# A change to a kernel

A Trainium2 kernel in Tile for eight cores. Each change is traced through the code before it is run; then its result is given, and at the end why.

## The inputs

From the reference program:

~~~python
kernel_name = 'mk_adj_preln_d4_adj_r2_5a9217'
~~~

The reference program's inputs, by name, type and shape, before any split over the cores:

~~~text
x: bfloat16 [2048, 128]
adj: bfloat16 [2048, 2048]
L0_gnn_weight: bfloat16 [128, 128]
L0_gnn_att_weight: bfloat16 [4, 64]
L2_gnn_W: bfloat16 [3, 128, 128]
L3_gnn_W: bfloat16 [128, 128]
L3_gnn_a: bfloat16 [1, 256]
~~~

## The kernel

This version passes the check below. Lines that stand in the diff are not repeated here, as marked.

~~~python
from concourse import mybir
import concourse.bass as bass
from concourse.masks import make_identity
BF = mybir.dt.bfloat16
F32 = mybir.dt.float32
OP = mybir.AluOpType
ACTF = mybir.ActivationFunctionType
AX = mybir.AxisListType
# ... lines 9 to 18 stand in the diff
    nc = tc.nc
    x, adj = ins["x"], ins["adj"]
    out = outs[0]
    PE, DVE, ACT = mybir.EngineType.PE, mybir.EngineType.DVE, mybir.EngineType.Activation
    with tc.sbuf_pool(name="sb", bufs=1) as sb, tc.sbuf_pool(name="wk", bufs=2) as wk, \
            tc.psum_pool(name="ps", bufs=1) as ps, tc.manual_schedule(engines={PE, DVE, ACT}):
        def psbig():
            return ps.tile([128, 2, 512], F32, name="pbig", tag="big", bufs=2)
        def psmm(shape, dt=F32):
            return ps.tile(shape, dt, name="pmm", tag="mm", bufs=2)
        def behind(ld, trig):
            tc.add_manual_dep(ld.ins, trig.ins.name, mybir.DependencyInfo(mybir.DependencyClass.Sync, mybir.DependencyReason.DATA),
# ... lines 31 to 41 stand in the diff
        arv = adj[bass.ds(pid * 256, 256), :].rearrange("(p t) j -> p t j", t=2)
# ... lines 43 to 53 stand in the diff
        ident = sb.tile([128, 128], BF, name="ident")
# ... lines 55 to 81 stand in the diff
                (recv,) = cc.sems
# ... lines 83 to 101 stand in the diff
        nc.gpsimd.tensor_tensor(out=tmp[:], in0=wext[:, 0:128].rearrange("p (h o) -> p h o", h=4).unsqueeze(1).to_broadcast([128, 2, 4, 32]),
                                in1=attb[:].rearrange("p h s o -> p s h o"), op=OP.mult)
        st = wk.tile([128, 2, 6], F32, name="st")
        mv = wk.tile([128, 2, 2], F32, name="mv")
        ls = wk.tile([128, 2], F32, name="ls")
        rs = wk.tile([128, 2], F32, name="rs")
        xc = wk.tile([128, 2, 128], F32, name="xc")
        for t in range(2):
            nc.vector.bn_stats(out=st[:, t], in_=xb[:, t])
        for t in range(2):
            nc.vector.bn_aggr(out=mv[:, t], in_=st[:, t])
        nc.scalar.activation(ls[:], mv[:, :, 1], ACTF.Ln, bias=epst[:, 0:1])
# ... lines 114 to 193 stand in the diff
            pbs[R] = psbig()
            for t in range(2):
                nc.tensor.matmul(pbs[R][:, t], mrow[:, t, R * 256 + 1:(R + 1) * 256:2], diag[:, t].rearrange("p h i -> p (h i)"),
                                 start=True, stop=True, skip_group_check=True)
        def relu(R):
            ea = wk.tile([128, 4, 2, 128], BF, name="ea", bufs=3)
            eas[R] = ea
            for h in range(4):
                src = pbs[R][:, :, h * 128:(h + 1) * 128]
                if h == 3 and R in DHELP:
                    nc.vector.tensor_scalar(out=ea[:, h], in0=src, scalar1=gn[:, R, h:h + 1], scalar2=0.0, op0=OP.add, op1=OP.max)
# ... lines 205 to 227 stand in the diff
                             start=first[t], stop=False, skip_group_check=True)
            first[t] = False
        def attC(R, t, last=False):
            for h in range(4):
# ... lines 232 to 297 stand in the diff
        acol = sb.tile([128, 8, 2, 256], BF, name="acol")
        acv = adj[:, bass.ds(pid * 256, 256)].rearrange("(r p t) i -> p r t i", r=8, t=2)
        for r in range(8):
            behind(nc.sync.dma_start(out=acol[:, r], in_=acv[:, r]), trigb)
        w2 = sb.tile([128, 3, 128], BF, name="w2")
        behind(nc.sync.dma_start(out=w2[:], in_=ins["L2_gnn_W"][:, :, :].rearrange("k o c -> o k c")), trigb)
        w3 = sb.tile([128, 128], BF, name="w3")
        behind(nc.sync.dma_start(out=w3[:], in_=ins["L3_gnn_W"][:, :]), trigb)
        a3 = sb.tile([128, 2, 128], BF, name="a3")
        behind(nc.sync.dma_start(out=a3[:].rearrange("p s o -> p (s o)"), in_=ins["L3_gnn_a"][:, :].to_broadcast([128, 256])), trigb)
        x1 = sb.tile([128, 2, 128], F32, name="x1")
# ... lines 309 to 399 stand in the diff
        for t in range(2):
# ... lines 401 to 450 stand in the diff
                                 start=(c == 0 and j % 2 == 0), stop=(c == 15), skip_group_check=True)
        pY = ps.tile([128, 2, 128], F32, name="pY", tag="acc1")
        a3ts = {}
        def finish(R, pn, js):
            lo, n = js[0] * 256, len(js) * 256
            sl = slice(lo, lo + n)
            if R not in a3ts:
                a3ts[R] = wk.tile([128, 512], BF, name="a3t")
            sq = wk.tile([128, 512], F32, name="sq")
            nc.scalar.activation(sq[:, sl], pn, ACTF.Square)
            nc.scalar.activation(sq[:, sl], sq[:, sl], ACTF.Ln, bias=epst[:, 1:2])
            rc = wk.tile([128, 512], BF, name="rc")
            nc.scalar.activation(rc[:, sl], sq[:, sl], ACTF.Exp, scale=-1.0)
            dT = wk.tile([128, 2, 256], BF, name="dT")
            for tj in js:
                nc.vector.tensor_scalar(out=dT[:, tj], in0=qr3[:], scalar1=sc(R, 2, tj), scalar2=1.0, op0=OP.mult, op1=OP.max)
            dn = wk.tile([128, 512], BF, name="dn")
            nc.vector.tensor_tensor(out=dn[:, sl], in0=pn, in1=dT[:].rearrange("p a b -> p (a b)")[:, sl], op=OP.mult)
            nc.vector.tensor_tensor(out=a3ts[R][:, sl], in0=dn[:, sl], in1=rc[:, sl], op=OP.mult)
        def ymm(R, js):
            for tj in js:
                for t in range(2):
                    nc.tensor.matmul(pY[:, t], a3ts[R][:, tj * 256 + t * 128:tj * 256 + (t + 1) * 128],
                                     evx[:, R, tj * 128:(tj + 1) * 128],
                                     start=(R == 0 and tj == 0 and t == 0), stop=(R == 7 and tj == 1), skip_group_check=True)
        pns = {}
        for R in range(4, 8):
            pn = psmm([128, 2, 256])
            pns[R] = pn
            for tj in range(2):
                for c in range(16):
                    nc.tensor.matmul(pn[:, tj], den3[c][:, R, tj * 128:(tj + 1) * 128], at[:, c // 2, c % 2],
                                     start=(c == 0 and tj == 0), stop=(c == 15), skip_group_check=True)
                if R == 4 and tj == 0:
                    finish(0, g1[0][:, 0], (0, 1))
                if R == 4 and tj == 1:
                    finish(1, g1[0][:, 1], (0, 1))
                    ymm(0, (0, 1))
                if R == 5 and tj == 0:
                    finish(2, g1[1][:, 0], (0, 1))
                    ymm(1, (0, 1))
                if R == 5 and tj == 1:
                    finish(3, g1[1][:, 1], (0, 1))
                    ymm(2, (0, 1))
                if R == 6 and tj == 0:
                    finish(4, pns[4][:].rearrange("p a b -> p (a b)"), (0, 1))
                    ymm(3, (0, 1))
                if R == 6 and tj == 1:
                    finish(5, pns[5][:].rearrange("p a b -> p (a b)"), (0, 1))
                    ymm(4, (0, 1))
                if R == 7 and tj == 0:
                    finish(6, pns[6][:].rearrange("p a b -> p (a b)"), (0, 1))
                    finish(7, pn[:, 0], (0,))
                    ymm(5, (0, 1))
        ymm(6, (0, 1))
        finish(7, pn[:, 1], (1,))
        ymm(7, (0,))
# ... lines 508 to 527 stand in the diff
~~~

## The check

Each version is built for the chip and then run in the instruction-level simulator with its race detector on. The run must end, and the outputs must be finite and agree with the reference within bounds. A version can fail by a data race, a semaphore race, a deadlock, NaN or inf, wrong values, a read of memory that it has not written, or a refusal by the build. The simulator fills memory that was never written with NaN and refuses most reads of bytes that still belong to an earlier tile. Tile gives a tile its slot at its first write; tiles of one tag take their slots in the order in which the code first writes them, while other ready work may be reordered; a deadlock over slots is found when the kernel is built. The race detector takes semaphore waits and drains, with what follows from them, as order. Queue order serves between TensorE's matmuls and transposes, except in the row-tile case below; on another engine it does not order a compute instruction's write after an earlier compute instruction's read, whatever the distance. It also counts as data races, when nothing orders them, two engines on one PSUM bank and 32-partition quadrant, reads included; two matmuls from different row tiles of one tiling mode into one bank and quadrant; and two Pool instructions in which different Q7 cores both read or both write the same 16 partitions, the cores being counted from each operand's start partition. A wait on an engine's compute instruction covers its earlier compute instructions. Most reads of SBUF or PSUM bytes last written under another tensor's name are refused, padding included.

## Change 1, to the kernel above

~~~diff
--- before.py
+++ after.py
@@ -9,10 +9,11 @@
 GROUPS = [list(range(8))]
 H = 4
 EPS = 1e-5
-NW0, NW1, NW2A, NW2, NW3, NW4A, NW4, NW5A, NW5 = 6, 3, 3, 6, 9, 3, 6, 3, 8
-DHELP = (1, 3, 5, 7)
+NWS, NW3, NW4, NW5A, NW5 = 8, 4, 6, 3, 5
+DHELP = (1, 5, 7)
 POOLR = (0, 2, 4, 6)
 LIM = 40.0
+TINY = 1e-30
 def input_shard_spec():
     return {"x": (("core_a", "core_b", "hbm"), None)}
 def kernel(tc, ins, outs):
@@ -31,11 +32,11 @@
                               reason="load behind the send")
         xb = sb.tile([128, 2, 128], BF, name="xb")
         nc.sync.dma_start(out=xb[:], in_=x[:, :].rearrange("(p t) f -> p t f", t=2))
+        attb = sb.tile([128, 4, 2, 32], BF, name="attb")
+        nc.sync.dma_start(out=attb[:].rearrange("p h s o -> p (h s o)"),
+                          in_=ins["L0_gnn_att_weight"][:, :].rearrange("(u h) o -> u (h o)", u=1).to_broadcast([128, 256]))
         wext = sb.tile([128, 136], BF, name="wext")
         nc.scalar.dma_start(out=wext[:, 0:128], in_=ins["L0_gnn_weight"][:, :])
-        attb = sb.tile([128, 4, 2, 32], BF, name="attb")
-        nc.scalar.dma_start(out=attb[:].rearrange("p h s o -> p (h s o)"),
-                            in_=ins["L0_gnn_att_weight"][:, :].rearrange("(u h) o -> u (h o)", u=1).to_broadcast([128, 256]))
         nc.scalar.preload_act_table_set("natural_log_exp_and_others")
         pid = nc.sync.partition_id()
         arow = sb.tile([128, 2, 2048], BF, name="arow")
@@ -43,11 +44,16 @@
         for q in range(2):
             for t in range(2):
                 nc.sync.dma_start(out=arow[:, t, q * 1024:(q + 1) * 1024], in_=arv[:, t, q * 1024:(q + 1) * 1024])
+        wz = sb.tile([128, 512], BF, name="wz")
+        nc.vector.memset(wz[:], 0.0)
         epst = sb.tile([128, 2], F32, name="epst")
         nc.vector.memset(epst[:, 0:1], EPS)
         nc.vector.memset(epst[:, 1:2], 1e-30)
         ones = sb.tile([128, 128], BF, name="ones")
         nc.vector.memset(ones[:], 1.0)
+        tinyb = sb.tile([128, 4, 33], BF, name="tinyb")
+        nc.vector.memset(tinyb[:], 0.0)
+        nc.vector.memset(tinyb[:, :, 32], TINY / 128)
         evbf = sb.tile([128, 8 * 396 + 64], BF, name="evb")
         nc.vector.memset(evbf[:, 8 * 396:], 0.0)
         evb = evbf[:, 0:8 * 396].rearrange("p (r f) -> p r f", r=8)
@@ -55,27 +61,34 @@
         make_identity(nc, ident[:])
         identf = sb.tile([128, 128], F32, name="identf")
         make_identity(nc, identf[:])
-        def ln_a(src, t, st, mv):
-            nc.vector.bn_stats(out=st[:, t], in_=src[:, t])
-            nc.vector.bn_aggr(out=mv[:, t], in_=st[:, t])
-        def ln_tiles(src, dst, ts):
+        def after(a, b):
+            tc.add_manual_dep(a.ins, b.ins.name, mybir.DependencyInfo(mybir.DependencyClass.NoSync, mybir.DependencyReason.SCHED_ONLY),
+                              reason="queue order")
+        def ln2(pre, src, dst):
             st = wk.tile([128, 2, 6], F32, name="st")
             mv = wk.tile([128, 2, 2], F32, name="mv")
             ls = wk.tile([128, 2], F32, name="ls")
             rs = wk.tile([128, 2], F32, name="rs")
             xc = wk.tile([128, 2, 128], F32, name="xc")
-            lo, hi = ts[0], ts[-1] + 1
-            for t in ts:
-                nc.vector.bn_stats(out=st[:, t], in_=src[:, t])
-            for t in ts:
-                nc.vector.bn_aggr(out=mv[:, t], in_=st[:, t])
-            nc.scalar.activation(ls[:, lo:hi], mv[:, lo:hi, 1], ACTF.Ln, bias=epst[:, 0:1])
-            nc.scalar.activation(rs[:, lo:hi], ls[:, lo:hi], ACTF.Exp, scale=-0.5)
-            for t in ts:
-                nc.vector.tensor_scalar(out=xc[:, t], in0=src[:, t], scalar1=mv[:, t, 0:1], scalar2=0.0,
-                                        op0=OP.subtract, op1=OP.max)
-            for t in ts:
+            def sub(t):
+                nc.vector.tensor_scalar(out=xc[:, t], in0=src[:, t], scalar1=mv[:, t, 0:1], scalar2=0.0, op0=OP.subtract, op1=OP.max)
+            def scale(t):
                 nc.vector.tensor_scalar_mul(dst[:, t], xc[:, t], rs[:, t:t + 1])
+            def rstd(t):
+                nc.scalar.activation(ls[:, t:t + 1], mv[:, t, 1:2], ACTF.Ln, bias=epst[:, 0:1])
+                nc.scalar.activation(rs[:, t:t + 1], ls[:, t:t + 1], ACTF.Exp, scale=-0.5)
+            pre(0)
+            nc.vector.bn_stats(out=st[:, 0], in_=src[:, 0])
+            nc.vector.bn_aggr(out=mv[:, 0], in_=st[:, 0])
+            rstd(0)
+            sub(0)
+            pre(1)
+            nc.vector.bn_stats(out=st[:, 1], in_=src[:, 1])
+            scale(0)
+            nc.vector.bn_aggr(out=mv[:, 1], in_=st[:, 1])
+            rstd(1)
+            sub(1)
+            scale(1)
         def allgather(every, mine):
             m = mine if len(mine.shape) == 2 else mine.rearrange("p a b -> p (a b)")
             with tc.collective(replica_groups=GROUPS, shared_outs=[every], sems=1) as cc:
@@ -83,19 +96,19 @@
                 inc = cc.remote_dma_broadcast_einops(every, m, remote_sem=recv, repeat="R p f -> S p R f")
                 cc.wait_inc(recv, inc, acquire=[every])
                 return cc.last_trigger
-        def transpose2(src, dst):
-            pt = psmm([128, 2, 128], BF)
-            for t in range(2):
-                nc.tensor.transpose(pt[:, t], src[:, t], ident[:])
-            nc.vector.tensor_copy(dst[:], pt[:])
+        def allgather2(every, mine):
+            with tc.collective(replica_groups=GROUPS, shared_outs=every, sems=2) as cc:
+                incs = [cc.remote_dma_broadcast_einops(e, m, remote_sem=s, repeat="R p f -> S p R f")
+                        for e, m, s in zip(every, mine, cc.sems)]
+                for e, s, inc in zip(every, cc.sems, incs):
+                    cc.wait_inc(s, inc, acquire=[e])
+                return cc.last_trigger
         def warm(n, src=None):
             pw_ = psbig()
             for _ in range(n):
-                nc.tensor.matmul(pw_[:, 0], ident[:], at[:, 0].rearrange("p a b -> p (a b)") if src is None else src, start=True, stop=True,
-                                 skip_group_check=True)
-        def after(a, b):
-            tc.add_manual_dep(a.ins, b.ins.name, mybir.DependencyInfo(mybir.DependencyClass.NoSync, mybir.DependencyReason.SCHED_ONLY),
-                              reason="queue order")
+                nc.tensor.matmul(pw_[:, 0], ident[:] if src is None else ones[:], at[:, 0].rearrange("p a b -> p (a b)") if src is None else src,
+                                 start=True, stop=True, skip_group_check=True)
+        warm(NWS, wz[:])
         h0 = sb.tile([128, 2, 128], BF, name="h0")
         wa = sb.tile([128, 2, 4], F32, name="wa")
         tmp = wk.tile([128, 2, 4, 32], F32, name="watmp", bufs=1)
@@ -114,80 +127,89 @@
         nc.scalar.activation(rs[:], ls[:], ACTF.Exp, scale=-0.5)
         for t in range(2):
             nc.vector.tensor_scalar(out=xc[:, t], in0=xb[:, t], scalar1=mv[:, t, 0:1], scalar2=0.0, op0=OP.subtract, op1=OP.max)
+        for t in range(2):
+            nc.vector.tensor_scalar_mul(h0[:, t], xc[:, t], rs[:, t:t + 1])
         nc.vector.tensor_reduce(out=wa[:], in_=tmp[:], axis=AX.X, op=OP.add)
-        for t in range(2):
-            nc.vector.tensor_scalar_mul(h0[:, t], xc[:, t], rs[:, t:t + 1])
         nc.vector.tensor_copy(wext[:, 128:136], wa[:].rearrange("p s h -> p (s h)"))
         mrow = sb.tile([128, 2, 2048], BF, name="mrow")
-        mdeg = sb.tile([128, 2, 2], F32, name="mdeg")
         def mask_rows(q, t):
             nc.vector.tensor_scalar(out=mrow[:, t, q * 1024:(q + 1) * 1024], in0=arow[:, t, q * 1024:(q + 1) * 1024],
-                                    scalar1=0.0, scalar2=0.0, op0=OP.is_gt, op1=OP.add, accum_out=mdeg[:, t, q:q + 1])
+                                    scalar1=0.0, scalar2=None, op0=OP.is_gt)
+        mt = sb.tile([128, 8, 2, 256], BF, name="mt")
+        colps = {}
+        def cols_t(srct, q):
+            pt = psmm([128, 2, 2, 256], BF)
+            colps[q] = pt
+            for rr in range(2):
+                for tj in range(2):
+                    for t in range(2):
+                        nc.tensor.transpose(pt[:, rr, tj, t * 128:(t + 1) * 128],
+                                            srct[:, t, (2 * q + rr) * 256 + tj:(2 * q + rr + 1) * 256:2], ident[:])
+        def cols_e(dst, q, act):
+            if act:
+                nc.scalar.copy(dst[:, 2 * q:2 * q + 2], colps[q][:])
+            else:
+                nc.vector.tensor_copy(dst[:, 2 * q:2 * q + 2], colps[q][:])
         paya = sb.tile([128, 18], F32, name="paya")
+        pcl = paya[:, 2:18].rearrange("p (t h) -> p t h", t=2)
         h0T = sb.tile([128, 2, 128], BF, name="h0T")
         pt0 = psmm([128, 2, 128], BF)
         for t in range(2):
             nc.tensor.transpose(pt0[:, t], h0[:, t], ident[:])
-        nc.scalar.activation(h0T[:], pt0[:], ACTF.Copy, accum_out=paya[:, 9:10])
-        pwh = psmm([128, 2, 136])
+        nc.scalar.activation(h0T[:], pt0[:], ACTF.Copy, accum_out=paya[:, 0:1])
+        pwh = ps.tile([128, 2, 136], F32, name="pwh", tag="acc1")
         for t in range(2):
             nc.tensor.matmul(pwh[:, t], h0T[:, t], wext[:], start=(t == 0), stop=(t == 1), skip_group_check=True)
         mask_rows(0, 0)
-        pcl = sb.tile([128, 2, 8], F32, name="pcl")
-        nc.vector.tensor_scalar(out=pcl[:], in0=pwh[:, :, 128:136], scalar1=LIM, scalar2=-LIM, op0=OP.min, op1=OP.max)
-        nc.vector.tensor_copy(paya[:, 10:18].rearrange("p (t h) -> p t h", t=2), pcl[:, :, 4:8])
-        nc.vector.tensor_copy(paya[:, 0:8].rearrange("p (t h) -> p t h", t=2), pwh[:, :, 132:136])
-        nc.vector.tensor_reduce(out=paya[:, 8:9], in_=pwh[:, :, 128:136], axis=AX.XY, op=OP.max, apply_absolute_value=True)
+        nc.vector.tensor_scalar(out=pcl, in0=pwh[:, :, 128:136], scalar1=LIM, scalar2=-LIM, op0=OP.min, op1=OP.max)
+        nc.vector.tensor_reduce(out=paya[:, 1:2], in_=pwh[:, :, 128:136], axis=AX.XY, op=OP.max, apply_absolute_value=True)
         eva = sb.tile([128, 8, 18], F32, name="eva")
-        allgather(eva[:], paya[:])
         payb = sb.tile([128, 396], BF, name="payb")
         payD = payb[:, 0:264].rearrange("p (t h o) -> p t h o", t=2, h=4)
         payC = payb[:, 264:396].rearrange("p (h o) -> p h o", h=4)
         ec = sb.tile([128, 3, 4], F32, name="ec")
         rf = sb.tile([128, 2, 4], F32, name="rf")
-        nc.scalar.activation(ec[:, 0:2], pcl[:, :, 4:8], ACTF.Exp, scale=0.2)
-        nc.scalar.activation(ec[:, 2], pcl[:, 1, 4:8], ACTF.Exp)
-        nc.scalar.activation(rf[:], pcl[:, :, 0:4], ACTF.Exp, scale=0.8)
-        nc.scalar.copy(payD[:, :, :, 32], ec[:, 0:2])
-        nc.scalar.copy(payC[:, :, 32], ec[:, 2])
-        whv = pwh[:, :, 0:128].rearrange("p t (h o) -> p t h o", h=4)
+        diag = sb.tile([128, 2, 4, 128], BF, name="diag")
+        with tc.collective(replica_groups=GROUPS, shared_outs=[eva[:], evb], sems=2) as cc:
+            ra, rb = cc.sems
+            ia = cc.remote_dma_broadcast_einops(eva[:], paya[:], remote_sem=ra, repeat="R p f -> S p R f")
+            nc.scalar.activation(ec[:, 0:2], pcl[:, :, 4:8], ACTF.Exp, scale=0.2)
+            nc.scalar.activation(ec[:, 2], pcl[:, 1, 4:8], ACTF.Exp)
+            nc.scalar.activation(rf[:], pcl[:, :, 0:4], ACTF.Exp, scale=0.8)
+            nc.scalar.copy(payD[:, :, :, 32], ec[:, 0:2])
+            nc.scalar.copy(payC[:, :, 32], ec[:, 2])
+            whv = pwh[:, :, 0:128].rearrange("p t (h o) -> p t h o", h=4)
+            nc.vector.tensor_tensor(out=payD[:, :, :, 0:32], in0=whv, in1=ec[:, 0:2].unsqueeze(3).to_broadcast([128, 2, 4, 32]), op=OP.mult)
+            nc.vector.tensor_tensor(out=payC[:, :, 0:32], in0=whv[:, 1], in1=ec[:, 2].unsqueeze(2).to_broadcast([128, 4, 32]), op=OP.mult)
+            for h in range(4):
+                nc.vector.tensor_scalar_mul(diag[:, 0, h], ident[:], rf[:, 0, h:h + 1])
+            ib = cc.remote_dma_broadcast_einops(evb, payb[:], remote_sem=rb, repeat="R p f -> S p R f")
+            trigb = cc.last_trigger
+            dgi = nc.gpsimd.affine_select(out=diag[:, 1], in_=rf[:, 1].unsqueeze(2).to_broadcast([128, 4, 128]), compare_op=OP.is_equal,
+                                          fill=0.0, base=0, pattern=[[0, 4], [-1, 128]], channel_multiplier=1)
+            after(dgi, trigb)
+            cc.wait_inc(ra, ia, acquire=[eva[:]])
+            cc.wait_inc(rb, ib, acquire=[evb])
+        mask_rows(0, 1)
+        cols_t(mrow, 0)
+        cols_e(mt, 0, False)
+        payw = sb.tile([128, 136], F32, name="payw")
+        nc.scalar.copy(payw[:, 0:128].bitcast(BF).rearrange("p (t f) -> p t f", t=2), pwh[:, :, 0:128])
+        nc.scalar.copy(payw[:, 128:136].rearrange("p (t h) -> p t h", t=2), pwh[:, :, 132:136])
         praw = sb.tile([128, 2, 4], F32, name="praw")
-        nc.vector.tensor_copy(praw[:], pwh[:, :, 128:132])
-        nc.vector.tensor_tensor(out=payD[:, :, :, 0:32], in0=whv, in1=ec[:, 0:2].unsqueeze(3).to_broadcast([128, 2, 4, 32]), op=OP.mult)
-        nc.vector.tensor_tensor(out=payC[:, :, 0:32], in0=whv[:, 1], in1=ec[:, 2].unsqueeze(2).to_broadcast([128, 4, 32]), op=OP.mult)
-        trigb = allgather(evb, payb[:])
-        payw = sb.tile([128, 2, 128], BF, name="payw")
-        nc.scalar.copy(payw[:], pwh[:, :, 0:128])
-        diag = sb.tile([128, 2, 4, 128], BF, name="diag")
+        nc.scalar.copy(praw[:], pwh[:, :, 128:132])
         rrow = sb.tile([128, 4, 256], BF, name="rrow")
-        for t in range(2):
-            for h in range(4):
-                if t == 0:
-                    nc.vector.tensor_scalar_mul(diag[:, t, h], ident[:], rf[:, t, h:h + 1])
-                else:
-                    nc.scalar.mul(diag[:, t, h], ident[:], rf[:, t, h:h + 1])
-        mask_rows(0, 1)
-        for t in range(2):
-            prr = ps.tile([128, 4, 128], F32, name="prr", tag=f"acc{t}")
-            nc.tensor.matmul(prr[:].rearrange("p h i -> p (h i)"), ones[:], diag[:, t].rearrange("p h i -> p (h i)"), start=True, stop=True)
-            nc.scalar.copy(rrow[:, :, t * 128:(t + 1) * 128], prr[:])
-        mt = sb.tile([128, 8, 2, 256], BF, name="mt")
-        def mask_cols(q, act):
-            pt = psmm([128, 2, 2, 256], BF)
-            for rr in range(2):
-                for tj in range(2):
-                    for t in range(2):
-                        nc.tensor.transpose(pt[:, rr, tj, t * 128:(t + 1) * 128],
-                                            mrow[:, t, (2 * q + rr) * 256 + tj:(2 * q + rr + 1) * 256:2], ident[:])
-            if act:
-                nc.scalar.copy(mt[:, 2 * q:2 * q + 2], pt[:])
-            else:
-                nc.vector.tensor_copy(mt[:, 2 * q:2 * q + 2], pt[:])
+        prr = psbig()
+        for t in range(2):
+            nc.tensor.matmul(prr[:, t], ones[:], diag[:, t].rearrange("p h i -> p (h i)"), start=True, stop=True, skip_group_check=True)
+            nc.scalar.copy(rrow[:, :, t * 128:(t + 1) * 128], prr[:, t].rearrange("p (h i) -> p h i", h=4))
         gg = sb.tile([128, 8, 4], F32, name="gg")
         gn = sb.tile([128, 8, 4], F32, name="gn")
-        nc.scalar.activation(gg[:], eva[:, :, 10:14], ACTF.Exp, scale=0.8)
         nc.scalar.activation(gn[:], eva[:, :, 14:18], ACTF.Exp, scale=-0.8)
+        nc.scalar.activation(gg[:], eva[:, :, 6:10], ACTF.Exp, scale=0.8)
+        mask_rows(1, 0)
         nc.vector.tensor_scalar(out=gn[:], in0=gn[:], scalar1=-1.0, scalar2=None, op0=OP.mult)
+        mask_rows(1, 1)
         pat = [ps.tile([128, 4, 96], F32, name=f"pat{t}", tag=f"acc{t}") for t in range(2)]
         pbs, ems, eas, emi = {}, {}, {}, {}
         def dg(R):
@@ -205,23 +227,22 @@
                 else:
                     nc.scalar.activation(ea[:, h], src, ACTF.Relu, bias=gn[:, R, h:h + 1])
         def vmask(R):
-            ev = wk.tile([128, 4, 256], BF, name="ev", bufs=3)
+            ev = wk.tile([128, 4, 256], BF, name="ev", bufs=4)
             for h in range(4):
                 nc.vector.tensor_scalar(out=ev[:, h], in0=rrow[:, h], scalar1=gg[:, R, h:h + 1], scalar2=1.0,
                                         op0=OP.mult, op1=OP.max)
-            em = wk.tile([128, 4, 256], BF, name="em", bufs=3)
+            em = wk.tile([128, 4, 256], BF, name="em", bufs=4)
             ems[R] = em
             eng = nc.gpsimd if R in POOLR else nc.vector
             emi[R] = eng.tensor_tensor(out=em[:], in0=ev[:], in1=mt[:, R, 0].unsqueeze(1).to_broadcast([128, 4, 256]), op=OP.mult)
             if R in POOLR:
                 after(emi[R], trigb)
         first = [True, True]
-        def attD(R, t, last=False):
+        def attD(R, t):
             sl = slice(t * 128, (t + 1) * 128)
             for h in range(4):
                 nc.tensor.matmul(pat[t][:, h], ems[R][:, h, sl], evb[:, R, h * 33:h * 33 + 96],
-                                 start=first[t] and h == 0, stop=last and h == 3, skip_group_check=True)
-            first[t] = False
+                                 start=False, stop=False, skip_group_check=True)
         def mpay(R, t):
             sl = slice(t * 128, (t + 1) * 128)
             nc.tensor.matmul(pat[t][:, :, 0:33], mt[:, R, 1, sl], evb[:, R, 132:264].rearrange("p (h o) -> p h o", h=4),
@@ -232,66 +253,49 @@
                 o = R * 396 + 264 + h * 33
                 nc.tensor.matmul(pat[t][:, h], eas[R][:, h, t], evbf[:, o:o + 96],
                                  start=False, stop=last and h == 3, skip_group_check=True)
-        def ordD(R):
-            for t in range(2):
-                attD(R, t)
-        def ordC(R):
-            for t in range(2):
-                mpay(R, t)
-                attC(R, t)
-        mask_cols(0, False)
+        hs = sb.tile([128, 1], F32, name="hs")
+        hsr = sb.tile([128, 128], BF, name="hsr")
+        flg = sb.tile([128, 1], F32, name="flg")
+        evw = sb.tile([128, 8, 136], F32, name="evw")
+        VO = [0, 2, 1, 4, 3, 6, 5, 7]
+        AO = {0: (), 1: (1,), 2: (0,), 3: (3, 2), 4: (), 5: (5, 4), 6: (6,), 7: (7,)}
         dg(0)
         dg(1)
+        cols_t(mrow, 1)
         vmask(0)
-        mask_rows(1, 0)
-        vmask(1)
-        mask_rows(1, 1)
-        mask_cols(1, False)
+        cols_e(mt, 1, False)
         vmask(2)
-        emp = sb.tile([128, 2], F32, name="emp")
-        hs = sb.tile([128, 1], F32, name="hs")
-        hsr = sb.tile([128, 128], BF, name="hsr")
-        meanb = sb.tile([128, 4, 33], BF, name="meanb")
-        dge = sb.tile([128, 2, 128], BF, name="dge")
-        flg = sb.tile([128, 1], F32, name="flg")
-        evw = sb.tile([128, 8, 256], BF, name="evw")
-        DPOS = {0: (), 1: (1,), 2: (0,), 3: (3,), 4: (2,), 5: (5,), 6: (4,), 7: (7, 6)}
         for R in range(8):
             relu(R)
-            if R + 3 < 8 and R != 0:
-                vmask(R + 2)
-            elif R in (5, ):
-                vmask(R + 2)
+            if R == 0:
+                vmask(VO[2])
+            if R + 3 < 8:
+                vmask(VO[R + 3])
             if R in (0, 2):
-                mask_cols(2 + R // 2, False)
-            for r in DPOS[R]:
-                if R < 7:
-                    ordD(r)
+                cols_t(mrow, 2 + R // 2)
+                cols_e(mt, 2 + R // 2, R == 2)
             if R < 7:
-                ordC(R)
-            if R + 2 < 8:
-                dg(R + 2)
-            if R == 2:
-                nc.vector.tensor_tensor(out=emp[:], in0=mdeg[:, :, 0], in1=mdeg[:, :, 1], op=OP.add)
-                nc.vector.tensor_scalar(out=emp[:], in0=emp[:], scalar1=0.0, scalar2=None, op0=OP.is_equal)
-                nc.vector.tensor_reduce(out=hs[:], in_=eva[:, :, 9], axis=AX.X, op=OP.add)
-                nc.vector.tensor_scalar(out=hsr[:], in0=hs[:].to_broadcast([128, 128]), scalar1=1.0 / 2048.0, scalar2=None, op0=OP.mult)
                 for t in range(2):
-                    nc.vector.tensor_scalar_mul(dge[:, t], ident[:], emp[:, t:t + 1])
-                nc.vector.memset(meanb[:, :, 32], 1.0)
-                nc.vector.tensor_reduce(out=flg[:], in_=eva[:, :, 8], axis=AX.X, op=OP.max)
-                pmean = psmm([128, 128])
-                nc.tensor.matmul(pmean[:], hsr[:], wext[:, 0:128], start=True, stop=True)
-                nc.vector.tensor_copy(meanb[:, :, 0:32], pmean[:].rearrange("p (h o) -> p h o", h=4))
-            if R == 4:
+                    mpay(R, t)
+                    attC(R, t)
+                if R + 2 < 8:
+                    dg(R + 2)
+                for r in AO[R]:
+                    for t in range(2):
+                        attD(r, t)
+            if R == 3:
+                nc.vector.tensor_reduce(out=hs[:], in_=eva[:, :, 0], axis=AX.X, op=OP.add)
+                nc.vector.tensor_scalar(out=hsr[:], in0=hs[:].to_broadcast([128, 128]), scalar1=TINY / 2048.0, scalar2=None, op0=OP.mult)
                 for t in range(2):
-                    nc.tensor.matmul(pat[t][:, :, 0:33], dge[:, t], meanb[:], start=False, stop=False, skip_group_check=True)
-        for t in range(2):
-            for r in DPOS[7]:
+                    nc.tensor.matmul(pat[t][:, :, 0:33], ones[:], tinyb[:], start=False, stop=False, skip_group_check=True)
+                    nc.tensor.matmul(pat[t][:, :, 0:32], hsr[:], wext[:, 0:128].rearrange("p (h o) -> p h o", h=4),
+                                     start=False, stop=False, skip_group_check=True)
+                nc.vector.tensor_reduce(out=flg[:], in_=eva[:, :, 1], axis=AX.X, op=OP.max)
+        for t in range(2):
+            for r in AO[7]:
                 attD(r, t)
             mpay(7, t)
             attC(7, t, True)
-        warm(NW0, mrow[:, 0, 0:512])
         trigw = allgather(evw[:], payw[:])
         after(trigw, emi[2])
         after(emi[4], trigw)
@@ -309,91 +313,91 @@
         h1 = sb.tile([128, 2, 128], BF, name="h1")
         den = sb.tile([128, 2, 4], F32, name="den")
         att = sb.tile([128, 2, 4, 32], F32, name="att")
-        for t in range(2):
+        def attdiv(t):
             nc.vector.reciprocal(den[:, t], pat[t][:, :, 32])
             nc.vector.tensor_tensor(out=att[:, t], in0=pat[t][:, :, 0:32], in1=den[:, t].unsqueeze(2).to_broadcast([128, 4, 32]), op=OP.mult)
-        for t in range(2):
+        def res0(t):
+            attdiv(t)
             nc.vector.tensor_add(x1[:, t], xb[:, t], att[:, t].rearrange("p h o -> p (h o)"))
-            ln_tiles(x1, h1, (t,))
+        ln2(res0, x1, h1)
+        ev1 = [sb.tile([128, 8, 128], BF, name=f"ev1{t}") for t in range(2)]
+        allgather2([e[:] for e in ev1], [h1[:, t] for t in range(2)])
         at = sb.tile([128, 8, 2, 256], BF, name="at")
-        def adj_cols(q, act):
-            pt = psmm([128, 2, 2, 256], BF)
-            for rr in range(2):
-                for tj in range(2):
-                    for t in range(2):
-                        nc.tensor.transpose(pt[:, rr, tj, t * 128:(t + 1) * 128],
-                                            arow[:, t, (2 * q + rr) * 256 + tj:(2 * q + rr + 1) * 256:2], ident[:])
-            if act:
-                nc.scalar.copy(at[:, 2 * q:2 * q + 2], pt[:])
-            else:
-                nc.vector.tensor_copy(at[:, 2 * q:2 * q + 2], pt[:])
-        ev1 = sb.tile([128, 8, 256], BF, name="ev1")
-        allgather(ev1[:], h1[:])
-        adj_cols(0, True)
-        adj_cols(1, False)
-        pdeg = psmm([128, 2, 96])
+        pdeg = ps.tile([128, 2, 96], F32, name="pdeg", tag="acc0")
         for t in range(2):
             for c in range(16):
                 nc.tensor.matmul(pdeg[:, t], acol[:, c // 2, c % 2, t::2], ones[:, 0:96],
                                  start=(t == 0 and c == 0), stop=(c == 15), skip_group_check=True)
         idg = sb.tile([128, 2], F32, name="idg")
         dz = sb.tile([128, 2], F32, name="dz")
+        cols_t(arow, 0)
+        cols_e(at, 0, True)
         nc.vector.tensor_scalar(out=dz[:], in0=pdeg[:, :, 0], scalar1=0.0, scalar2=None, op0=OP.is_equal)
         nc.vector.tensor_add(idg[:], pdeg[:, :, 0], dz[:])
         nc.vector.reciprocal(idg[:], idg[:])
         nc.vector.tensor_scalar(out=dz[:], in0=dz[:], scalar1=-1.0, scalar2=1.0, op0=OP.mult, op1=OP.add)
         nc.vector.tensor_mul(idg[:], idg[:], dz[:])
+        cols_t(arow, 1)
+        cols_e(at, 1, False)
         w2T = sb.tile([128, 3, 128], BF, name="w2T")
-        pw = psmm([128, 3, 128], BF)
+        pw = ps.tile([128, 3, 128], BF, name="pw", tag="acc1")
         for k in range(3):
             nc.tensor.transpose(pw[:, k], w2[:, k], ident[:])
         w2f = sb.tile([128, 3, 128], F32, name="w2f")
+        x2 = sb.tile([128, 2, 128], F32, name="x2")
+        h2 = sb.tile([128, 2, 128], BF, name="h2")
+        p1 = [psmm([128, 128]) for t in range(2)]
+        for tj in range(2):
+            for t in range(2):
+                for r in range(8):
+                    nc.tensor.matmul(p1[t][:], acol[:, r, tj, t::2], ev1[tj][:, r],
+                                     start=(tj == 0 and r == 0), stop=(tj == 1 and r == 7))
+        def res1(t):
+            nc.vector.scalar_tensor_tensor(out=x2[:, t], in0=p1[t][:], scalar=idg[:, t:t + 1], in1=x1[:, t],
+                                           op0=OP.mult, op1=OP.add)
+        ln2(res1, x2, h2)
+        ev2 = [sb.tile([128, 8, 128], BF, name=f"ev2{t}") for t in range(2)]
+        allgather2([e[:] for e in ev2], [h2[:, t] for t in range(2)])
+        cols_t(arow, 2)
+        cols_e(at, 2, True)
+        cols_t(arow, 3)
+        cols_e(at, 3, False)
+        h2T = sb.tile([128, 2, 128], BF, name="h2T")
+        pt2 = psmm([128, 2, 128], BF)
+        for t in range(2):
+            nc.tensor.transpose(pt2[:, t], h2[:, t], ident[:])
+        nc.scalar.copy(h2T[:], pt2[:])
         nc.vector.tensor_copy(w2f[:], pw[:])
-        nc.vector.tensor_sub(w2T[:, 0], w2f[:, 0], w2f[:, 2])
         nc.vector.tensor_copy(w2T[:, 1], w2f[:, 1])
         nc.vector.tensor_scalar_mul(w2T[:, 2], w2f[:, 2], 2.0)
-        warm(NW1)
-        x2 = sb.tile([128, 2, 128], F32, name="x2")
-        h2 = sb.tile([128, 2, 128], BF, name="h2")
-        for t in range(2):
-            p1 = psmm([128, 128])
-            for c in range(16):
-                nc.tensor.matmul(p1[:], acol[:, c // 2, c % 2, t::2], ev1[:, c // 2, (c % 2) * 128:(c % 2 + 1) * 128],
-                                 start=(c == 0), stop=(c == 15))
-            nc.vector.scalar_tensor_tensor(out=x2[:, t], in0=p1[:], scalar=idg[:, t:t + 1], in1=x1[:, t],
-                                           op0=OP.mult, op1=OP.add)
-            ln_tiles(x2, h2, (t,))
-        ev2 = sb.tile([128, 8, 256], BF, name="ev2")
-        allgather(ev2[:], h2[:])
-        h2T = sb.tile([128, 2, 128], BF, name="h2T")
-        transpose2(h2, h2T)
-        adj_cols(2, True)
-        adj_cols(3, False)
-        warm(NW2)
+        nc.vector.tensor_sub(w2T[:, 0], w2f[:, 0], w2f[:, 2])
         w3a = sb.tile([128, 2], F32, name="w3a")
         tmp3 = wk.tile([128, 2, 128], F32, name="tmp3", bufs=1)
-        nc.vector.tensor_tensor(out=tmp3[:], in0=w3[:].unsqueeze(1).to_broadcast([128, 2, 128]), in1=a3[:], op=OP.mult)
+        nc.gpsimd.tensor_tensor(out=tmp3[:], in0=w3[:].unsqueeze(1).to_broadcast([128, 2, 128]), in1=a3[:], op=OP.mult)
+        pT = psmm([128, 256])
+        for r in range(8):
+            nc.tensor.matmul(pT[:], ev2[0][:, r], at[:, r, 0], start=(r == 0), stop=False, skip_group_check=True)
+        for t in range(2):
+            for r in range(8):
+                nc.tensor.matmul(pT[:, t * 128:(t + 1) * 128], ev2[1][:, r], at[:, r, 1, t * 128:(t + 1) * 128],
+                                 start=False, stop=(r == 7), skip_group_check=True)
+        t1T = sb.tile([128, 2, 128], BF, name="t1T")
+        pV = psmm([128, 2, 128])
+        v = sb.tile([128, 2, 128], BF, name="v")
+        nc.vector.tensor_copy(t1T[:, 0], pT[:, 0:128])
+        nc.scalar.copy(t1T[:, 1], pT[:, 128:256])
+        for t in range(2):
+            nc.tensor.matmul(pV[:, t], t1T[:, t], w2T[:, 2], start=(t == 0), stop=(t == 1), skip_group_check=True)
+        nc.vector.tensor_copy(v[:, 0], pV[:, 0])
+        nc.scalar.copy(v[:, 1], pV[:, 1])
+        ev3 = [sb.tile([128, 8, 128], BF, name=f"ev3{t}") for t in range(2)]
+        allgather2([e[:] for e in ev3], [v[:, t] for t in range(2)])
         nc.vector.tensor_reduce(out=w3a[:], in_=tmp3[:], axis=AX.X, op=OP.add)
         w3e = sb.tile([128, 130], BF, name="w3e")
         nc.vector.tensor_copy(w3e[:, 0:128], w3[:])
         nc.vector.tensor_copy(w3e[:, 128:130], w3a[:])
         w3r = sb.tile([128, 2, 128], BF, name="w3r")
         nc.vector.tensor_copy(w3r[:], w3a[:].unsqueeze(2).to_broadcast([128, 2, 128]))
-        pT = psmm([128, 256])
-        for c in range(16):
-            nc.tensor.matmul(pT[:], ev2[:, c // 2, (c % 2) * 128:(c % 2 + 1) * 128], at[:, c // 2, c % 2],
-                             start=(c == 0), stop=(c == 15))
-        t1T = sb.tile([128, 2, 128], BF, name="t1T")
-        nc.vector.tensor_copy(t1T[:, 0], pT[:, 0:128])
-        nc.scalar.copy(t1T[:, 1], pT[:, 128:256])
-        pV = psmm([128, 2, 128])
-        for t in range(2):
-            nc.tensor.matmul(pV[:, t], t1T[:, t], w2T[:, 2], start=(t == 0), stop=(t == 1), skip_group_check=True)
-        v = sb.tile([128, 2, 128], BF, name="v")
-        nc.vector.tensor_copy(v[:, 0], pV[:, 0])
-        nc.scalar.copy(v[:, 1], pV[:, 1])
-        ev3 = sb.tile([128, 8, 256], BF, name="ev3")
-        allgather(ev3[:], v[:])
         x3 = sb.tile([128, 2, 128], F32, name="x3")
         h3 = sb.tile([128, 2, 128], BF, name="h3")
         p2 = [psmm([128, 128]) for t in range(2)]
@@ -401,50 +405,53 @@
             nc.tensor.matmul(p2[t][:], h2T[:, t], w2T[:, 0], start=True, stop=False)
             nc.tensor.matmul(p2[t][:], t1T[:, t], w2T[:, 1], start=False, stop=False)
         warm(NW3)
-        for t in range(2):
-            for c in range(16):
-                nc.tensor.matmul(p2[t][:], at[:, c // 2, c % 2, t * 128:(t + 1) * 128],
-                                 ev3[:, c // 2, (c % 2) * 128:(c % 2 + 1) * 128], start=False, stop=(c == 15))
+        for tj in range(2):
+            for t in range(2):
+                for r in range(8):
+                    nc.tensor.matmul(p2[t][:], at[:, r, tj, t * 128:(t + 1) * 128], ev3[tj][:, r],
+                                     start=False, stop=(tj == 1 and r == 7))
+        def res2(t):
             nc.vector.tensor_add(x3[:, t], p2[t][:], x2[:, t])
-            ln_tiles(x3, h3, (t,))
-        warm(NW4A)
+        ln2(res2, x3, h3)
+        warm(2)
         h3T = sb.tile([128, 2, 128], BF, name="h3T")
-        transpose2(h3, h3T)
-        pay4 = sb.tile([128, 134], F32, name="pay4")
-        h3Tf = h3T[:].rearrange("p t f -> p (t f)")
+        pay4 = sb.tile([128, 2, 67], F32, name="pay4")
         prc = ps.tile([128, 2, 256], F32, name="prc", tag="acc0")
-        for s in range(2):
-            nc.tensor.matmul(prc[:, s], w3r[:, s], h3Tf, start=(s == 0), stop=(s == 1), skip_group_check=True)
-        pxw = psmm([128, 2, 130])
-        for t in range(2):
+        pxw = ps.tile([128, 2, 130], F32, name="pxw", tag="acc1")
+        for t in range(2):
+            pt3 = psmm([128, 128], BF)
+            nc.tensor.transpose(pt3[:], h3[:, t], ident[:])
+            nc.vector.tensor_copy(h3T[:, t], pt3[:])
+            nc.tensor.matmul(prc[:, 0, t * 128:(t + 1) * 128], w3r[:, 0], h3T[:, t], start=(t == 0), stop=(t == 1), skip_group_check=True)
             nc.tensor.matmul(pxw[:, t], h3T[:, t], w3e[:], start=(t == 0), stop=(t == 1), skip_group_check=True)
-        nc.scalar.activation(pay4[:, 0:128].bitcast(BF), prc[:, 0], ACTF.Exp, scale=0.99)
-        sc4 = pay4[:, 128:134].rearrange("p (s t) -> p s t", s=3)
-        nc.scalar.activation(sc4[:, 0], pxw[:, :, 129], ACTF.Exp)
-        nc.scalar.activation(sc4[:, 1], pxw[:, :, 129], ACTF.Exp, scale=0.01)
-        nc.scalar.activation(sc4[:, 2], pxw[:, :, 128], ACTF.Exp, scale=0.99)
-        ev4 = sb.tile([128, 8, 134], F32, name="ev4")
-        allgather(ev4[:], pay4[:])
+            nc.scalar.activation(pay4[:, t, 0:64].bitcast(BF), prc[:, 0, t * 128:(t + 1) * 128], ACTF.Exp, scale=0.99)
+            nc.scalar.activation(pay4[:, t, 64:65], pxw[:, t, 129:130], ACTF.Exp)
+            nc.scalar.activation(pay4[:, t, 65:66], pxw[:, t, 129:130], ACTF.Exp, scale=0.01)
+            nc.scalar.activation(pay4[:, t, 66:67], pxw[:, t, 128:129], ACTF.Exp, scale=0.99)
+        ev4 = sb.tile([128, 8, 2, 67], F32, name="ev4")
+        allgather2([ev4[:, :, t] for t in range(2)], [pay4[:, t] for t in range(2)])
         xw = sb.tile([128, 2, 128], BF, name="xw")
         nc.vector.tensor_copy(xw[:], pxw[:, :, 0:128])
         evx = sb.tile([128, 8, 256], BF, name="evx")
         allgather(evx[:], xw[:])
+        for t in range(2):
+            nc.tensor.matmul(prc[:, 1, t * 128:(t + 1) * 128], w3r[:, 1], h3T[:, t], start=False, stop=(t == 1), skip_group_check=True)
         qr3 = sb.tile([128, 256], BF, name="qr3")
         nc.scalar.activation(qr3[:], prc[:, 1], ACTF.Exp, scale=0.99)
         warm(NW4)
         def sc(R, k, t):
-            return ev4[:, R, 128 + k * 2 + t:129 + k * 2 + t]
+            return ev4[:, R, t, 64 + k:65 + k]
         DTAGS = {0: "arow", 1: "mrow", 2: "mt", 3: "acol", 4: "evb"}
         den3 = []
         g1 = [psbig() for _ in range(2)]
-        brow = ev4[:].bitcast(BF)[:, :, 0:256]
+        brow = ev4[:].rearrange("p r t f -> p (r t) f")[:, :, 0:64].bitcast(BF)
         for c in range(16):
             if c % 2 == 0:
                 dpair = sb.tile([128, 2, 8, 256], BF, name=f"den3_{c}", tag=DTAGS.get(c // 2, f"den3_{c}"))
             d = dpair[:, c % 2]
             den3.append(d)
-            nc.vector.tensor_scalar(out=d, in0=brow, scalar1=sc(c // 2, 0, c % 2), scalar2=sc(c // 2, 1, c % 2),
-                                    op0=OP.mult, op1=OP.max)
+            nc.vector.tensor_scalar(out=d.rearrange("p r (t f) -> p (r t) f", t=2), in0=brow, scalar1=sc(c // 2, 0, c % 2),
+                                    scalar2=sc(c // 2, 1, c % 2), op0=OP.mult, op1=OP.max)
             for j in range(8):
                 nc.tensor.matmul(g1[j // 4][:, (j % 4) // 2, (j % 2) * 256:(j % 2 + 1) * 256],
                                  d[:, j // 2, (j % 2) * 128:(j % 2 + 1) * 128], at[:, c // 2, c % 2],
@@ -508,20 +515,22 @@
         warm(NW5A)
         ymm(7, (1,))
         y = sb.tile([128, 2, 128], BF, name="y")
-        nc.vector.tensor_scalar_mul(y[:, 0], pY[:, 0], sc4[:, 1, 0:1])
-        nc.scalar.mul(y[:, 1], pY[:, 1], sc4[:, 1, 1:2])
-        ev5 = sb.tile([128, 8, 256], BF, name="ev5")
-        allgather(ev5[:], y[:])
+        nc.vector.tensor_scalar_mul(y[:, 0], pY[:, 0], pay4[:, 0, 65:66])
+        nc.scalar.mul(y[:, 1], pY[:, 1], pay4[:, 1, 65:66])
+        ev5 = [sb.tile([128, 8, 128], BF, name=f"ev5{t}") for t in range(2)]
+        allgather2([e[:] for e in ev5], [y[:, t] for t in range(2)])
         warm(NW5)
         xo = sb.tile([128, 2, 128], BF, name="xo")
-        for t in range(2):
-            p3 = psmm([128, 128])
-            for c in range(16):
-                nc.tensor.matmul(p3[:], at[:, c // 2, c % 2, t * 128:(t + 1) * 128],
-                                 ev5[:, c // 2, (c % 2) * 128:(c % 2 + 1) * 128], start=(c == 0), stop=(c == 15))
-            nc.vector.tensor_add(xo[:, t], p3[:], x3[:, t])
-        ev6 = sb.tile([128, 8, 256], BF, name="ev6")
-        allgather(ev6[:], xo[:])
-        ov = out[:, :].rearrange("(r p t) f -> p r (t f)", r=8, t=2)
+        p3 = [psmm([128, 128]) for t in range(2)]
+        for tj in range(2):
+            for t in range(2):
+                for r in range(8):
+                    nc.tensor.matmul(p3[t][:], at[:, r, tj, t * 128:(t + 1) * 128], ev5[tj][:, r],
+                                     start=(tj == 0 and r == 0), stop=(tj == 1 and r == 7))
+        for t in range(2):
+            nc.vector.tensor_add(xo[:, t], p3[t][:], x3[:, t])
+        ev6 = sb.tile([128, 8, 2, 128], BF, name="ev6")
+        allgather2([ev6[:, :, t] for t in range(2)], [xo[:, t] for t in range(2)])
+        ov = out[:, :].rearrange("(r p t) f -> p r t f", r=8, t=2)
         nc.sync.dma_start(out=ov[:, 0:4], in_=ev6[:, 0:4])
         nc.scalar.dma_start(out=ov[:, 4:8], in_=ev6[:, 4:8])
~~~

### Trace

1. Hunks in diff order.
   - Constants: `DHELP` loses 3, and `TINY` is new.
   - Loads: the `attb` load moves to the sync queue.
   - New tiles: `wz` and `tinyb`.
   - Helpers: `ln2`, `allgather2` (two semaphores) and a reworked `warm`.
   - Masks: `mask_rows` drops its accumulator; `cols_t`/`cols_e` split the transposes (tag "mm") from their evacuation into `mt` or `at`.
   - Payload and collective: `paya` has a new layout, `pwh` moves to tag "acc1", one collective carries `eva` and `evb`, and Pool builds `diag[:, 1]`.
   - Attention loop: `VO` and `AO` orders, `ev`/`em` with bufs=4, and the tiny-weight mean.
   - Later layers: split gathers `ev1`, `ev2`, `ev3`, `ev5`, `ev6`, `ev4` as [128,8,2,67], and accumulators on acc0/acc1.

2. `paya` layout. `pcl` is columns 2 to 17, so t=0 holds 2..9 and t=1 holds 10..17. The logits h=4..7 are 6..9 and 14..17. `gg` reads 6:10 and `gn` reads 14:18. Column 0 comes from `accum_out` and column 1 from the reduction; all 18 are written before the send.

3. `warm(NWS, wz[:])` is called before `at` exists. The expression `at[...] if src is None else src` evaluates `at` only when `src` is None, and `ones` and `wz` are memset first. This closes.

4. PSUM. "big" takes 2 x 2 banks, "mm" 2, and acc0 and acc1 one each: 8 in all. `pwh` then `pat1` share acc1; the readers of `pwh` (`pcl`, `paya`, `payD`, `payC`, `payw`, `praw`) all stand before the first `mpay(0, 1)`. ACT and DVE both read `pwh`'s bank; both name one tile, whose cross-engine accesses Tile orders by bank.

5. Does `attD` with `start=False` meet stale bits? `mpay(0, t)` has `start=first[t]` and runs at R=0, while the first `attD` is at R=1. The Trainium skill's PSUM page says that the first flag clears the whole bank's bits in the written quadrants, so columns 33..95 of each head are then overwritten by `attC(0, t)`. `prc` behaves the same way: the t=0 write of half 0 clears the bank, and later writes to untouched columns overwrite.

6. Slots of `em`, bufs=4, first writes in order 0, 2, 1, 4, 3, 6, 5, 7. `em[3]` at R=1 needs one release, `attD(1)` at R=1, whose `attC(1)` needs the DVE relu issued before it. `em[6]` needs a second, `attD(0)` at R=2; `em[5]` a third, `attD(3)` at R=3; `em[7]` at R=4 a fourth, `attD(2)` at R=3. If slots rotated strictly, `em[7]` would instead need `attD(4)` at R=5, behind `attC(5)` and thus the DVE part of `relu(5)`, which follows `em[7]` on DVE. Slots come from a pool of free ones, so the fourth release suffices and no cycle forms.

7. Are the mask columns that `vmask` reads written by then? The reading line is `in1=mt[:, R, 0].unsqueeze(1)...`. The writers are `cols_e(mt, q, ...)`, filling `mt[:, 2 * q:2 * q + 2]`: q=0 gives rows 0,1; q=1 rows 2,3; q=2 rows 4,5; q=3 rows 6,7. Before the loop come `cols_e(mt, 0, False)`, `vmask(0)`, `cols_e(mt, 1, False)` and `vmask(2)`. Rows 0 and 2 are ready.

8. Loop trip R=0. After `relu(0)`, `if R == 0: vmask(VO[2])` gives `vmask(1)`; row 1 is ready. Then `if R + 3 < 8: vmask(VO[R + 3])` gives VO[3] = 4, so `vmask(4)` issues its product over `mt[:, 4, 0]`. Only after that comes `if R in (0, 2):` with `cols_t(mrow, 2)` and `cols_e(mt, 2, False)`, the first writer of rows 4 and 5. In code order the read stands before any write of those bytes.

9. Could the schedule turn it round? 4 is in `POOLR`, so the product runs on Pool, behind `trigw` through `after(emi[4], trigw)`, and might physically run late. Tile derives dependencies from code order: the later `cols_e(mt, 2)` writes what the earlier product reads, so it is a write after a read and must wait for the product. The delay therefore holds the write back too. Nothing else writes `mt[:, 4:6]`: `mt` is a bufs=1 tile with no memset.

10. Trip R=1: VO[4] = 3, and row 3 is ready from q=1. Trip R=2: VO[5] = 6, so `vmask(6)` reads `mt[:, 6, 0]`, again ahead of `cols_t(mrow, 3)` and `cols_e(mt, 3, True)` in the same trip. Trip R=3 gives VO[6] = 5 and R=4 gives VO[7] = 7, both after their writers. Old code: `vmask(4)` stood at R=2, after `mask_cols(2)` at R=0, and `vmask(6)` at R=4, after `mask_cols(3)` at R=2. The new order has moved both reads ahead by two trips.

11. Does the wait on the product make a cycle instead? `emi[4]` waits for `trigw`, which waits for `emi[2]` and `payw`. `payw` is written by ACT copies before the loop, and `emi[2]` needs `ev[2]` and `mt` row 2, both early on DVE. None of them needs `cols_e(mt, 2)`, so the product can run, and it reads unwritten bytes.

12. Remaining places. `brow` is [128,16,128] bf16 with rows 134 apart, and `d` regroups to the same shape. `sc` reads 64+k, matching the stores at 64, 65 and 66. `p1` and `p3` give each t its own bank, with `start` at tj=0, r=0. `pT` starts once over 256 columns. `tmp3` on Pool uses SBUF only. The tiny terms stay in fp32's normal range. None of these fails.

13. Weighing. The reads of `mt[:, 4, 0]` and `mt[:, 6, 0]` before their only writers hold on every schedule, because the code order fixes the dependency. Fresh `mt` bytes have never been written, so the simulator should stop at the Pool product for R=4 before any NaN reaches an output. The forecast is a read of unwritten memory.

Verdict before the run: it reads memory that it has not written, or goes out of bounds (chance of passing: 4 in 100).

### Result

The version read memory that it had not written, or went out of bounds.

~~~text
concourse.bass_interp.WorkerFailure: Worker process crashed during simulation: 4 (exit code 1), 5 (exit code 1), 6 (exit code 1), 7 (exit code 1)
Worker 4 raised RuntimeError: Attempt to read data for sbuf tensor mt_172 (id: 26) accessed memory that's uninitialized
(The other workers' errors are in this exception's `raised`, and on stderr.)
~~~

## Trying a fix

Steps 7 to 10 of the trace found this fault. The `mt_172` of the message is the tile `mt`; it names no row. The products of `vmask(4)` and `vmask(6)` stand before `cols_e(mt, 2, False)` and `cols_e(mt, 3, True)`. The repair must put each writer first and keep the `VO` order.

~~~diff
--- before.py
+++ after.py
@@ -270,9 +270,9 @@
             if R == 0:
                 vmask(VO[2])
-            if R + 3 < 8:
-                vmask(VO[R + 3])
             if R in (0, 2):
                 cols_t(mrow, 2 + R // 2)
                 cols_e(mt, 2 + R // 2, R == 2)
+            if R + 3 < 8:
+                vmask(VO[R + 3])
             if R < 7:
                 for t in range(2):
~~~

Rows 4 and 5 are now written at R=0 before `vmask(4)`, rows 6 and 7 at R=2 before `vmask(6)`. TensorE's order is unchanged. The Pool product for R=6 gains a wait on an ACT copy that stands after `relu(2)`; its transposes need only `attD(1)` and older work, so no cycle appears. Tile and slot counts stay. The main risk is a second fault in the later split gathers, which the early stop hid. Chance of passing: 77 in 100.

The patched version passed the check.

The pass confirms that the two early reads were the whole failure, and that no fault in the split gathers hid behind them. It did not test either row's move alone, and the patched version was not run on a chip. The patch cures the fault: the rows of `mt` that a product reads are filled before it. The `VO` order stays. It gives up issuing `vmask(4)` and `vmask(6)` ahead of those transposes and copies. By the code, rows 6 and 7 could also be filled in trip R=1.

## Why change 1 failed

The rule that decides the case, that unwritten memory must as a rule not be read, is the check's and the message's. Before the change these lines were protected by their order in the code: row 4 was read at R=2 after `mask_cols(2, False)` at R=0, and row 6 at R=4 after `mask_cols(3, False)` at R=2. By the code's dataflow a chip would be harmed too, since the product would use whatever the bytes held instead of the mask (not run).

The trace in hindsight. The forecast was right, and by the true cause. Step 8 decided it; step 9 rightly shut out rescue by the delayed Pool product, and step 10 found the second read.

The first result settles that the build accepts the order and that the simulator stops at a read of `mt`. It leaves open which of the two rows stopped it. That the run got as far as such a read fits step 11, which found no cycle in the early order. The patched version has neither early read, so its pass does not test step 11; it bears out step 12, since no further failure showed.

To carry over. When a loop's work is reordered through an index table, write out for each trip which row is read and which trip and line first writes it; a read placed before its only writer in Tile code makes that writer wait for it, so a later issue of the read does not save it.
